# A change to a kernel

A Trainium2 kernel in raw Bass. Each change is traced through the code before it is run; then its result is given, and at the end why.

## The inputs

The reference program's inputs, by name, type and shape:

~~~text
x: float32 [16, 128, 512]
ctx_2048: float32 [16, 128, 512]
mask_BxS2_ik0: int32 [16, 128]
mask_Bx1xSxS2_ff0: float32 [16, 1, 128, 128]
mask_BxS2_bf1: bool [16, 128]
L0_xattn_q_w: float32 [512, 512]
L0_xattn_q_b: float32 [512]
L0_xattn_kv_w: float32 [512, 1024]
L0_xattn_kv_b: float32 [1024]
L0_xattn_out_w: float32 [512, 512]
L0_xattn_out_b: float32 [512]
L0_xattn_postnorm_w: float32 [512]
L0_xattn_mlp_w1: float32 [512, 2048]
L0_xattn_mlp_b1: float32 [2048]
L0_xattn_mlp_w2: float32 [2048, 512]
L0_xattn_mlp_b2: float32 [512]
L1_xattn_Wq: float32 [512, 512]
L1_xattn_bq: float32 [512]
L1_xattn_Wk: float32 [512, 128]
L1_xattn_bk: float32 [128]
L1_xattn_Wv: float32 [512, 128]
L1_xattn_bv: float32 [128]
L1_xattn_Wo: float32 [512, 512]
L1_xattn_bo: float32 [512]
L1_xattn_gamma: float32 [512]
L1_xattn_beta: float32 [512]
L2_xattn_ln1_w: float32 [512]
L2_xattn_ln1_b: float32 [512]
L2_xattn_q_w: float32 [512, 512]
L2_xattn_q_b: float32 [512]
L2_xattn_k_w: float32 [512, 512]
L2_xattn_k_b: float32 [512]
L2_xattn_v_w: float32 [512, 512]
L2_xattn_v_b: float32 [512]
L2_xattn_cproj_w: float32 [512, 512]
L2_xattn_cproj_b: float32 [512]
L2_xattn_ln2_w: float32 [512]
L2_xattn_ln2_b: float32 [512]
L2_xattn_fc_w: float32 [512, 2048]
L2_xattn_fc_b: float32 [2048]
L2_xattn_proj_w: float32 [2048, 512]
L2_xattn_proj_b: float32 [512]
L3_xattn_q_w: float32 [512, 512]
L3_xattn_q_b: float32 [512]
L3_xattn_kv_w: float32 [512, 1024]
L3_xattn_kv_b: float32 [1024]
L3_xattn_out_w: float32 [512, 512]
L3_xattn_out_b: float32 [512]
L3_xattn_postnorm_w: float32 [512]
L3_xattn_mlp_w1: float32 [512, 2048]
L3_xattn_mlp_b1: float32 [2048]
L3_xattn_mlp_w2: float32 [2048, 512]
L3_xattn_mlp_b2: float32 [512]
~~~

## The kernel

This version passes the check below. Parts that the changes do not touch are left out, as marked.

~~~python
from contextlib import ExitStack
import numpy as np
import concourse.bass as bass
from concourse import mybir
ALU = mybir.AluOpType
ACT = mybir.ActivationFunctionType
AX = mybir.AxisListType
F32 = mybir.dt.float32
F32R = mybir.dt.float32r
BF16 = mybir.dt.bfloat16
I32 = mybir.dt.int32
U8 = mybir.dt.uint8
P = 128
B = 16
PAIRS = B // 2
D = 512
FB = D // P
HID = 4 * D
NBLK = HID // P
ROWB = 4
GROUPS = B // ROWB
MASKED = -1e30
KB = 256
LATENT, GQA, CROSS = "latent", "gqa", "cross"
class Layer:
    def __init__(self, n, kind, first_round, first_use, homes, probs, blocks):
        self.n, self.kind = n, kind
        self.b0, self.p0, self.r0, self.u0 = B * n, PAIRS * n, first_round, first_use
        self.per_pair = 2 if kind == CROSS else 4
        self.rounds = PAIRS * self.per_pair
        self.segs = 2 if kind == LATENT else 4
        self.seg = D // self.segs
        self.scale = {LATENT: 1.0 / 32, GQA: 0.25, CROSS: float(np.float32(1.0) / np.sqrt(32).astype(np.float32))}[kind]
        self.eps = 1e-5 if kind == CROSS else 1e-6
        self.homes, self.probs = homes, probs
        self.mlp = kind != GQA
        self.blocks = blocks
    def round(self, p, k):
        return self.r0 + p * self.per_pair + k
    def use(self, p, k):
        return self.u0 + p * self.per_pair + k
    def root(self, b, k=0):
        return {0: b, 1: B + 2 * b + k, 2: 3 * B + b, 3: 4 * B + b}[self.n]
class Mlp:
    def __init__(self, m, y, first_use):
        self.m, self.y, self.g0, self.u0 = m, y, GROUPS * m, first_use
def build(nc, ins, out):
    L = [Layer(0, LATENT, 0, 0, {"k": (0, 1), "v": (2, 3), "q": (4, 5), "o": (6, 7)}, 12,
# ... lines 49 to 54 left out
    M = {0: Mlp(0, L[0], 32), 2: Mlp(1, L[2], 84), 3: Mlp(2, L[3], 120)}
    ctx = ExitStack()
    with ctx:
        def sb(name, shape, dt):
            return ctx.enter_context(nc.sbuf_tensor(name, shape, dt))
        def sem(name):
            return ctx.enter_context(nc.semaphore(name))
        C_KB = 76
        with nc.sbuf_tensor("plain_low", [P, 8 * 2048], F32) as plain_low, \
                nc.sbuf_tensor("plain_high", [P, 8 * 2048], F32) as plain_high, \
                nc.sbuf_tensor("plain_work", [P, C_KB * KB], F32) as plain_work:
# ... lines 66 to 68 left out
        def shaped(v, shape):
            names = "abcd"[:len(shape)]
            if len(shape) == 1:
                return v
            return v.rearrange(f"p ({' '.join(names)}) -> p {' '.join(names)}", **dict(zip(names[1:], shape[1:])))
        def work(t, at_kb, *shape):
            at, n = int(at_kb * KB), int(np.prod(shape))
            return shaped(t[2][:, at:at + n], shape)
        def slots(t, s, *shape):
            at, n = (s % 8) * 2048, int(np.prod(shape))
            return shaped(t[s // 8][:, at:at + n], shape)
        W = [slots(rounded, s, 2048) for s in range(16)]
        XC = work(rounded, 0, 2, FB, 4 * P)
        KT_L = work(rounded, 16, 2, 4, 4 * P)
        KT_G = [work(rounded, 16 + 4 * h, 2, 2, 2 * P) for h in range(2)]
        KT_C = work(rounded, 16, 2, 4, 2 * P)
        QT = work(rounded, 48, 2, 4, 2 * P)
        V_L = [work(plain, 32 + 8 * h, 4, D) for h in range(2)]
        V_C = [work(plain, 32 + 4 * h, 2, D) for h in range(2)]
        V_G = [work(plain, 32 + 2 * h, 8, 2, 32) for h in range(2)]
        x_nat = work(plain, 56, 2, D)
        stage = work(plain, 56, FB, 4 * P)
        qk_mask = work(plain, 60, 2, 2, P)
        hidden = work(plain, 64, 2, D)
        wide_bias = work(plain, 68, D)
# ... lines 94 to 101 left out
        UT = work(rounded, 0, 2, FB, D)
        G = work(rounded, 16, 4, 2, D)
# ... lines 104 to 107 left out
        def prob(y):
            return [slots(plain, y.probs + h, 4, D) for h in range(2)]
        def prob_t(y):
            return work(plain, 36, 4, D) if y.kind == GQA else slots(plain, y.probs + 2, 4, D)
        def heads_t(y):
            return slots(rounded, 15 if y.kind == GQA else y.probs + 3, 2, 2, 4, P)
        ident = sb("ident", [P, P], F32)
        cols = sb("columns", [P, 4, 44], F32)
        ones_row = sb("ones_row", [P, P], BF16)
        neg_max = sb("neg_max", [P, 2, 4, 4], F32)
        row_sum = sb("row_sum", [P, 2, 4, 4], F32)
        inv_sum = sb("inv_sum", [P, 2, 4, 4], F32)
# ... lines 120 to 128 left out
        PS = ctx.enter_context(nc.psum_tensor("banks", [P, 8, D], F32))
        def rows(name):
            return nc.dram_tensor(name, [B, P, D], F32).ap()
# ... lines 132 to 136 left out
        ctx_split = nc.dram_tensor("ctx_split", [PAIRS, P, 2, FB, 2 * P], F32).ap()
        def group_of(t, g):
            return t[ROWB * g:ROWB * (g + 1)].rearrange("r p n -> p r n")
        filled = [sem(f"filled{i}") for i in range(4)]
        evac = [sem(f"evacuated{i}") for i in range(4)]
        s_filled = [sem(f"scores_filled{i}") for i in range(4)]
        s_free = [sem(f"scores_free{i}") for i in range(4)]
        hi_done = sem("hi_done")
        ident_zero, ones_zero, ident_done, consts, cols_loaded = sem("ident_zero"), sem("ones_zero"), sem("ident_done"), sem("consts"), sem("cols_loaded")
        maxed, exped, inverted, normed = sem("maxed"), sem("exped"), sem("inverted"), sem("normed")
        mask_loaded, mask_ready = sem("mask_loaded"), sem("mask_ready")
        qk_loaded = [sem(f"qk_mask_loaded{i}") for i in range(2)]
# ... lines 149 to 165 left out
        def wait(eng, s, value):
            if value > 0:
                eng.wait_ge(s, value)
        ring = {}
        def bank(key):
            return PS[:, 4 + ring[key] % 4, :]
        def begin(pe, key):
            n = len(ring)
            ring[key] = n
            wait(pe, evac[n % 4], n // 4)
            return PS[:, 4 + n % 4, :]
        def filled_by(key):
            return filled[ring[key] % 4]
        def evac_of(key):
            return evac[ring[key] % 4]
        def wait_filled(eng, key):
            eng.wait_ge(filled[ring[key] % 4], ring[key] // 4 + 1)
        def wait_evac(eng, key):
            eng.wait_ge(evac[ring[key] % 4], ring[key] // 4 + 1)
        hi_at = {}
        def hi_count(key):
            hi_at[key] = len(hi_at) + 1
            return 1
        def wait_hi(dve, key):
            dve.wait_ge(hi_done, hi_at[key])
        def col(y, i):
            return cols[:, y.n, i:i + 1]
        def of_round(y, k):
            return (k, 0) if y.kind == CROSS else (k % 2, k // 2)
        def stored_count(gb):
            return 16 * (gb // 2 + 1)
        def h_count(y, b):
            return 16 * ((B * (y.n - 1) + b) // 2 + 1)
        def c_index(y, p):
            return PAIRS * (y.n - 1) + p
        def mask_index(y, p):
            return PAIRS * {0: 0, 2: 1, 3: 2}[y.n] + p
        def aff_index(y, p, i):
            return 2 * p + i
        def v_last(y, p):
            return ("V", y.n, p, {LATENT: 3, GQA: 0, CROSS: 1}[y.kind])
        tile_table, first_tile, count = {}, {}, 0
        def attention_tiles(y):
# ... lines 209 to 214 left out
            for i, name in enumerate("qo" if y.kind == GQA else "kvqo"):
# ... lines 216 to 218 left out
                for f in range(FB):
                    t.append((a[i, f], D, W[hi][:, f * D:(f + 1) * D], W[lo][:, f * D:(f + 1) * D], y.scale if name == "q" else None))
            return t
        def mlp_tiles(y):
            t = []
            a = ins[f"mlp_w{y.n}"]
            for j in range(NBLK):
                s = y.blocks[j]
                t.append((a[j, 0], D, W[s][:, 0:D], W[s][:, D:2 * D], None))
                t.append((a[j, 1], D, W[s][:, 2 * D:3 * D], W[s][:, 3 * D:4 * D], None))
            return t
# ... lines 230 to 234 left out
        def load_tile(sp, key, i):
            n = first_tile[key] + i
            src, width = tile_table[key][i][:2]
            wait(sp, tile_split, n - 1)
            sp.dma_start(raw[:, n % 2, 0:width], src).then_inc(raw_loaded[n % 2], 16)
        def split_tile(pool, key, i):
            n = first_tile[key] + i
            src, width, hi, lo, scale = tile_table[key][i]
            buf = raw[:, n % 2, 0:width]
            pool.wait_ge(raw_loaded[n % 2], 16 * (n // 2 + 1))
            if scale is not None:
                pool.tensor_scalar(buf, buf, scale, 1.0, ALU.mult, ALU.mult).then_inc(raw_scaled, 1)
                pool.wait_ge(raw_scaled, scale_order.index((key, i)) + 1)
            pool.tensor_copy(hi, buf).then_inc(tile_hi, 1)
            pool.wait_ge(tile_hi, n + 1)
            pool.tensor_tensor(lo, buf, hi.bitcast(F32), ALU.subtract).then_inc(tile_split, 1)
        def tiles_ready(pe, key, i):
            pe.wait_ge(tile_split, first_tile[key] + i + 1)
        def three_passes(pe, dst, lhs, rhs, first, last):
            for n, (i, j) in enumerate(((1, 0), (0, 1), (0, 0))):
                mm = pe.matmul(dst, lhs(i), rhs(j), start=first and n == 0, stop=last and n == 2, skip_group_check=True)
            return mm
        def weight(y, name, h, f, lo, hi):
            if name in ("gk", "gv"):
                at = 1024 * h + 256 * f + (P if name == "gv" else 0)
                return W[10][:, at + lo:at + hi]
            return W[y.homes[name][h]][:, f * D + lo:f * D + hi]
        def pe_weights(pe, y, name):
            if y.n == 0 and name != "o":
                pe.wait_ge(head_ready, "kqv".index(name) + 1)
            elif y.kind == GQA:
                tiles_ready(pe, ("a", 1), {"kv": 3, "q": 7, "o": 11}[name])
            else:
                tiles_ready(pe, ("a", y.n), 3 if y.n == 0 else 4 * "kvqo".index(name) + 3)
        def pe_inputs(pe, y, p):
            if y.n == 0:
                pe.wait_ge(xc_ready, p + 1)
                return
            pe.wait_ge(c_loaded, 16 * (c_index(y, p) + 1))
            if y.kind == CROSS:
                pe.wait_ge(aff_split, 2 * p + 2)
            else:
                wait_evac(pe, ("X", y.n, p, 0))
                wait_evac(pe, ("X", y.n, p, 1))
        def pe_turn_x(pe, y, p):
            for i in range(2):
                dst = begin(pe, ("X", y.n, p, i))
                pe.wait_ge(x_loaded[i], 16 * (c_index(y, p) + 1))
                for f in range(FB):
                    mm = pe.transpose(dst[:, f * P:(f + 1) * P], x_nat[:, i, f * P:(f + 1) * P], ident[:, :])
                mm.then_inc(filled_by(("X", y.n, p, i)), 1)
# ... lines 286 to 306 left out
        def pe_queries(pe, y, p, i):
            if p == 0:
                pe_weights(pe, y, "q")
            key = ("Q", y.n, p, i)
            dst = begin(pe, key)
            for j in range(2):
                t = 2 * i + j
                for f in range(FB):
                    mm = three_passes(pe, dst[:, j * 256:j * 256 + 256], lambda h: weight(y, "q", h, f, t * P, t * P + P),
                                      lambda h: XC[:, h, f, 2 * P:4 * P], f == 0, f == FB - 1)
            mm.then_inc(filled_by(key), 1)
# ... lines 318 to 332 left out
        def pe_scores(pe, y, p, k):
            b, s = of_round(y, k)
            u = y.use(p, k)
            n_blk = 4 if y.kind == CROSS else 2
            if y.kind == GQA:
# ... lines 338 to 348 left out
            for i in range(n_blk):
                c = n_blk * s + i
                for r in range(4):
                    if i == 0:
                        wait(pe, s_free[r], u)
                    part = slice(32 * r, 32 * r + 32)
                    if y.kind == LATENT:
                        key_t = lambda h: KT_L[part, h, c, :].rearrange("p (x b n) -> p x b n", x=2, b=2)[:, :, b, :]
                    elif y.kind == GQA:
                        key_t = lambda h: KT_G[p % 2][part, h, :, b * P:(b + 1) * P]
                    else:
                        key_t = lambda h: KT_C[part, h, c, b * P:(b + 1) * P]
                    dst = PS[:, r, i * width:(i + 1) * width]
                    if y.kind != CROSS:
                        dst = dst.rearrange("p (x n) -> p x n", x=2)
                    mm = three_passes(pe, dst, lambda h: QT[part, h, c, b * P:(b + 1) * P], key_t, i == 0, y.kind == GQA and i == n_blk - 1)
                    if y.kind == GQA and i == n_blk - 1:
                        mm.then_inc(s_filled[r], 1)
            if y.kind != GQA:
                pe.wait_ge(mask_ready, mask_index(y, p) + 1)
                for r in range(4):
                    part = slice(32 * r, 32 * r + 32)
                    dst = PS[:, r, :].rearrange("p (i n) -> p i n", i=n_blk)[:, :, 0:P]
                    pe.matmul(dst, ones_row[part, :], mask_row[part, p % 2, b, :].unsqueeze(1).broadcast_to([32, n_blk, P]),
                              start=False, stop=True, skip_group_check=True).then_inc(s_filled[r], 1)
        def pe_turn_probs(pe, y, p, k):
            R = y.round(p, k)
            pr = prob(y)[R % 2]
            for r in range(4):
                key = ("T", R, r)
                dst = begin(pe, key)
                pe.wait_ge(normed, 4 * R + r + 1)
                for t in range(4):
                    mm = pe.transpose(dst[:, t * P:(t + 1) * P], pr[:, r, t * P:(t + 1) * P], ident[:, :])
                mm.then_inc(filled_by(key), 1)
        def pe_attend(pe, y, p, k):
            R = y.round(p, k)
# ... lines 386 to 423 left out
        def pe_turn_u(pe, m, g, f):
            key = ("u", m.g0 + g, f)
            dst = begin(pe, key)
            if f == 0:
                pe.wait_ge(u_loaded, 16 * (m.g0 + g + 1))
            for r in range(ROWB):
                mm = pe.transpose(dst[:, r * P:(r + 1) * P], u_nat[:, r, f * P:(f + 1) * P], ident[:, :])
            mm.then_inc(filled_by(key), 1)
# ... lines 432 to 486 left out
            pe_scores(pe, y, 0, 0)
            pe_queries(pe, y, 0, 1)
            pe_values(pe, y, 0, 0)
            for p in range(PAIRS):
                more = p + 1 < PAIRS
                pe_scores(pe, y, p, 1)
                pe_turn_probs(pe, y, p, 0)
                if more:
                    pe_turn_x(pe, y, p + 1)
                if p:
                    pe_out(pe, y, 2 * p - 1)
                pe_attend(pe, y, p, 0)
                if more:
                    pe_keys(pe, y, p + 1, 0)
                pe_scores(pe, y, p, 2)
                pe_turn_probs(pe, y, p, 1)
                if more:
                    pe_queries(pe, y, p + 1, 0)
                pe_attend(pe, y, p, 1)
                pe_scores(pe, y, p, 3)
                pe_turn_probs(pe, y, p, 2)
                if more:
                    pe_values(pe, y, p + 1, 0)
                pe_attend(pe, y, p, 2)
                if more:
                    pe_scores(pe, y, p + 1, 0)
                pe_turn_probs(pe, y, p, 3)
                pe_out(pe, y, 2 * p)
                pe_attend(pe, y, p, 3)
                if more:
                    pe_queries(pe, y, p + 1, 1)
            pe_out(pe, y, B - 1)
        def pe_cross(pe, y):
            pe_turn_x(pe, y, 0)
            for i in range(2):
                pe_keys(pe, y, 0, i)
            for i in range(2):
                pe_queries(pe, y, 0, i)
            pe_scores(pe, y, 0, 0)
            for i in range(2):
                pe_values(pe, y, 0, i)
            for p in range(PAIRS):
                more = p + 1 < PAIRS
                pe_scores(pe, y, p, 1)
                pe_turn_probs(pe, y, p, 0)
                if more:
                    pe_turn_x(pe, y, p + 1)
                pe_attend(pe, y, p, 0)
                if more:
                    for i in range(2):
                        pe_keys(pe, y, p + 1, i)
                    for i in range(2):
                        pe_queries(pe, y, p + 1, i)
                else:
                    for f in range(FB):
                        pe_turn_u(pe, M[y.n], 0, f)
                if p:
                    pe_out(pe, y, 2 * p - 1)
                if more:
                    pe_scores(pe, y, p + 1, 0)
                pe_turn_probs(pe, y, p, 1)
                pe_out(pe, y, 2 * p)
                pe_attend(pe, y, p, 1)
                if more:
                    for i in range(2):
                        pe_values(pe, y, p + 1, i)
            pe_out(pe, y, B - 1)
        def pe_mlp(pe, m):
            y = m.y
            def up(g, j):
                if j == 0:
                    for f in range(FB):
                        if y.kind == CROSS:
                            pe.wait_ge(aff_split, 2 * PAIRS + FB * g + f + 1)
                        else:
                            wait_evac(pe, ("u", m.g0 + g, f))
                if g == 0:
                    tiles_ready(pe, ("m", y.n), 2 * j)
                key = ("h", m.g0 + g, j)
                dst = begin(pe, key)
                home = W[y.blocks[j]]
                for f in range(FB):
                    mm = three_passes(pe, dst, lambda h: home[:, h * D + f * P:h * D + (f + 1) * P], lambda h: UT[:, h, f, :],
                                      f == 0, f == FB - 1)
                mm.then_inc(filled_by(key), 1)
            def down(g, j):
                if g == 0:
                    tiles_ready(pe, ("m", y.n), 2 * j + 1)
                pe.wait_ge(g_ready, (m.g0 + g) * NBLK + j + 1)
                home = W[y.blocks[j]]
                for r in range(ROWB):
                    if j == 0:
                        wait(pe, s_free[r], m.u0 + g)
                    mm = three_passes(pe, PS[:, r, :], lambda h: G[:, j % 4, h, r * P:(r + 1) * P],
                                      lambda h: home[:, (2 + h) * D:(3 + h) * D], j == 0, j == NBLK - 1)
                    if j == NBLK - 1:
                        mm.then_inc(s_filled[r], 1)
                if j < NBLK - 1:
                    mm.then_inc(down_done, 1)
            for g in range(GROUPS):
                for j in range(NBLK):
                    up(g, j)
                    if j >= 2:
                        down(g, j - 2)
                if g + 1 < GROUPS:
                    for f in range(FB):
                        pe_turn_u(pe, m, g + 1, f)
                elif y.n < 3:
                    pe_turn_x(pe, L[y.n + 1], 0)
                down(g, NBLK - 2)
                down(g, NBLK - 1)
        def act_copy(act, key, dst):
            wait_filled(act, key)
            act.activation(dst, bank(key), ACT.Copy).then_inc(evac_of(key), 1)
        def act_probs(act, y, p, k, r):
            R = y.round(p, k)
            act_copy(act, ("T", R, r), prob_t(y)[:, r, :])
        def act_exp(act, y, p, k, r):
            R = y.round(p, k)
            pr = prob(y)[R % 2]
            act.wait_ge(maxed, 4 * R + r + 1)
            for g in range(y.segs):
                part = slice(g * y.seg, (g + 1) * y.seg)
                src = pr[:, r, part] if y.kind == GQA else PS[:, r, part]
                last = act.activation(pr[:, r, part], src, ACT.Exp, bias=neg_max[:, R % 2, r, g:g + 1],
                                      accum_out=row_sum[:, R % 2, r, g:g + 1])
            last.then_inc(exped if y.kind == GQA else s_free[r], 1)
        def act_heads(act, y, p, k):
            R = y.round(p, k)
            b, s = of_round(y, k)
            key = ("O", R)
            ot = heads_t(y)
            n_blk = 4 if y.kind == CROSS else 2
            wait_filled(act, key)
            for i in range(n_blk):
                c = n_blk * s + i
                last = act.activation(ot[:, b, 0, c, :], bank(key)[:, i * P:(i + 1) * P], ACT.Identity, bias=col(y, 8 + c))
            last.then_inc(hi_done, hi_count(key))
        def act_keys(act, y, p, i):
            key = ("K", y.n, p, i)
            wait_filled(act, key)
            if y.kind == LATENT:
                act.activation(KT_L[:, 0, i, :], bank(key), ACT.Identity, bias=col(y, 4 + i)).then_inc(hi_done, hi_count(key))
            elif y.kind == GQA:
                act.activation(k_sum, bank(key)[:, 0:2 * P], ACT.Identity, bias=col(y, 4)).then_inc(k_summed, 1)
                act.wait_ge(k_summed, p + 1)
                act.activation(KT_G[p % 2][:, 0, 0, :], k_sum, ACT.Copy, scale=even[:, 0:1])
                act.activation(KT_G[p % 2][:, 0, 1, :], k_sum, ACT.Copy, scale=odd[:, 0:1]).then_inc(hi_done, hi_count(key))
            else:
                for j in range(2):
                    t = 2 * i + j
                    last = act.activation(KT_C[:, 0, t, :], bank(key)[:, j * 256:j * 256 + 256], ACT.Identity, bias=col(y, 4 + t))
                last.then_inc(hi_done, hi_count(key))
        def act_queries(act, y, p, i):
            key = ("Q", y.n, p, i)
            wait_filled(act, key)
            for j in range(2):
                t = 2 * i + j
                last = act.activation(QT[:, 0, t, :], bank(key)[:, j * 256:j * 256 + 256], ACT.Identity, bias=col(y, t))
            last.then_inc(hi_done, hi_count(key))
        def act_values(act, y, p, i):
            key = ("V", y.n, p, i)
            if y.kind == GQA:
                if p == 0:
                    act.wait_ge(v_zeroed, 1)
                wait_filled(act, key)
                src = bank(key)[:, 0:2 * P].rearrange("p (x e d) -> p x e d", e=2, d=16)
                act.activation(V_G[p % 2][:, :, 0, 0:16], src[:, :, 0, :], ACT.Copy)
                act.activation(V_G[p % 2][:, :, 1, 16:32], src[:, :, 1, :], ACT.Copy).then_inc(evac_of(key), 1)
            else:
                if y.n == 3 and p == 0:
                    act.wait_ge(m_stored, 64 * (M[2].g0 + GROUPS))
                act_copy(act, key, (V_L if y.kind == LATENT else V_C)[p % 2][:, i, :])
        def act_x(act, y, p, i):
            key = ("X", y.n, p, i)
            wait_filled(act, key)
            if y.kind == CROSS:
                wait(act, aff_split, 2 * p + i - 1)
                for f in range(FB):
                    last = act.activation(affine[:, i, f * P:(f + 1) * P], bank(key)[:, f * P:(f + 1) * P], ACT.Identity,
                                          bias=col(y, 24 + f), scale=col(y, 20 + f))
                last.then_inc(evac_of(key), 1)
            else:
                act.activation(XC[:, 0, :, 2 * P + i * P:2 * P + (i + 1) * P], bank(key).rearrange("p (f n) -> p f n", f=FB),
                               ACT.Copy).then_inc(hi_done, hi_count(key))
        def act_stage(act, p):
            act.wait_ge(stage_loaded, 16 * (p + 1))
            if p:
                wait_filled(act, ("V", 0, p - 1, 3))
                act.wait_ge(ctx_stored, 16 * p)
            for f in range(0, FB, 2):
                act.activation(XC[:, 0, f:f + 2, :], stage[:, f:f + 2, :], ACT.Copy).then_inc(xc_hi, 1)
        def act_turn_u(act, m, g, f):
            key, y = ("u", m.g0 + g, f), m.y
            wait_filled(act, key)
            if y.kind == CROSS:
                wait(act, aff_split, 2 * PAIRS + FB * g + f - 1)
                act.activation(affine[:, f % 2, :], bank(key), ACT.Identity, bias=col(y, 16 + f), scale=col(y, 12 + f)).then_inc(evac_of(key), 1)
            else:
                act.activation(UT[:, 0, f, :], bank(key), ACT.Copy, scale=col(y, 12 + f)).then_inc(hi_done, hi_count(key))
        def act_round(act, y, p, k, turned, between):
            if turned:
                act_probs(act, y, *turned, 0)
            if k is not None:
                act_exp(act, y, p, k, 0)
            if turned:
                act_probs(act, y, *turned, 2)
            if k is not None:
                act_exp(act, y, p, k, 1)
            between()
            if k is not None:
                act_exp(act, y, p, k, 2)
                act_exp(act, y, p, k, 3)
        def nothing():
            pass
        def act_latent(act, y):
            if y.n == 0:
                act.wait_ge(consts, N_CONSTS)
                act_stage(act, 0)
                for i, name in enumerate("kqv"):
                    act.wait_ge(head_loaded[name], 16)
                    act.activation(W[y.homes[name][0]], head_w[name], ACT.Copy, scale=y.scale if name == "q" else 1.0).then_inc(head_hi, 1)
            act_keys(act, y, 0, 0)
            act_keys(act, y, 0, 1)
            act_queries(act, y, 0, 0)
            act_round(act, y, 0, 0, None, nothing)
            act_keys(act, y, 0, 2)
            act_keys(act, y, 0, 3)
            act_queries(act, y, 0, 1)
            act_values(act, y, 0, 0)
            act_values(act, y, 0, 2)
            for p in range(PAIRS):
                more = p + 1 < PAIRS
                def inputs():
                    if more and y.n:
                        act_x(act, y, p + 1, 0)
                        act_x(act, y, p + 1, 1)
                    elif more:
                        act_stage(act, p + 1)
                act_round(act, y, p, 1, (p, 0), inputs)
                act_heads(act, y, p, 0)
                if more:
                    act_keys(act, y, p + 1, 0)
                    act_keys(act, y, p + 1, 1)
                act_round(act, y, p, 2, (p, 1), nothing)
                if more:
                    act_queries(act, y, p + 1, 0)
                else:
                    act_turn_u(act, M[y.n], 0, 0)
                    act_turn_u(act, M[y.n], 0, 1)
                act_heads(act, y, p, 1)
                if more:
                    act_values(act, y, p + 1, 0)
                act_round(act, y, p, 3, (p, 2), nothing)
                if more:
                    act_keys(act, y, p + 1, 2)
                else:
                    act_turn_u(act, M[y.n], 0, 2)
                    act_turn_u(act, M[y.n], 0, 3)
                act_heads(act, y, p, 2)
                if more:
                    act_keys(act, y, p + 1, 3)
                act_round(act, y, p + 1, 0 if more else None, (p, 3), nothing)
                act_heads(act, y, p, 3)
                if more:
                    act_queries(act, y, p + 1, 1)
                    act_values(act, y, p + 1, 2)
        def act_gqa(act, y):
            act_keys(act, y, 0, 0)
            act_queries(act, y, 0, 0)
            act_round(act, y, 0, 0, None, nothing)
            act_queries(act, y, 0, 1)
            act_values(act, y, 0, 0)
            act.wait_ge(m_stored, 64 * GROUPS)
            for p in range(PAIRS):
                more = p + 1 < PAIRS
                def inputs():
                    if more:
                        act_x(act, y, p + 1, 0)
                        act_x(act, y, p + 1, 1)
                act_round(act, y, p, 1, (p, 0), inputs)
                act_heads(act, y, p, 0)
                if more:
                    act_keys(act, y, p + 1, 0)
                act_round(act, y, p, 2, (p, 1), nothing)
                if more:
                    act_queries(act, y, p + 1, 0)
                act_heads(act, y, p, 1)
                act_round(act, y, p, 3, (p, 2), nothing)
                if more:
                    act_values(act, y, p + 1, 0)
                act_heads(act, y, p, 2)
                act_round(act, y, p + 1, 0 if more else None, (p, 3), nothing)
                act_heads(act, y, p, 3)
                if more:
                    act_queries(act, y, p + 1, 1)
        def act_cross(act, y):
            act_x(act, y, 0, 0)
            act_x(act, y, 0, 1)
            for i in range(2):
                act_keys(act, y, 0, i)
            for i in range(2):
                act_queries(act, y, 0, i)
            act_round(act, y, 0, 0, None, nothing)
            act_values(act, y, 0, 0)
            for p in range(PAIRS):
                more = p + 1 < PAIRS
                def inputs():
                    if more:
                        act_x(act, y, p + 1, 0)
                        act_x(act, y, p + 1, 1)
                act_round(act, y, p, 1, (p, 0), inputs)
                act_heads(act, y, p, 0)
                if more:
                    for i in range(2):
                        act_keys(act, y, p + 1, i)
                    for i in range(2):
                        act_queries(act, y, p + 1, i)
                else:
                    for f in range(FB):
                        act_turn_u(act, M[y.n], 0, f)
                act_round(act, y, p + 1, 0 if more else None, (p, 1), nothing)
                act_heads(act, y, p, 1)
                if more:
                    act_values(act, y, p + 1, 0)
        def act_mlp(act, m):
            y = m.y
            for g in range(GROUPS):
                for j in range(NBLK):
                    key = ("h", m.g0 + g, j)
                    wait_filled(act, key)
                    wait(act, g_ready, (m.g0 + g) * NBLK + j - 1)
                    act.activation(gelu[:, j % 2, :], bank(key), ACT.Gelu_apprx_tanh, bias=col(y, 28 + j)).then_inc(evac_of(key), 1)
                if g + 1 < GROUPS:
                    for f in range(FB):
                        act_turn_u(act, m, g + 1, f)
                elif y.n < 3:
                    act_x(act, L[y.n + 1], 0, 0)
                    act_x(act, L[y.n + 1], 0, 1)
        def dve_max(dve, y, p, k, r):
            R, u = y.round(p, k), y.use(p, k)
            dve.wait_ge(s_filled[r], u + 1)
            src = PS[:, r, :]
            if y.kind == GQA:
                pr = prob(y)[R % 2]
                b = of_round(y, k)[0]
                if k == 0 and r == 0:
                    dve.wait_ge(qk_loaded[p % 2], 16 * (p // 2 + 1))
                dve.tensor_tensor(pr[:, r, :].rearrange("p (u n) -> p u n", u=4), src.rearrange("p (u n) -> p u n", u=4),
                                  qk_mask[:, p % 2, b, :].unsqueeze(1).broadcast_to([P, 4, P]), ALU.add).then_inc(s_free[r], 1)
                dve.wait_ge(s_free[r], u + 1)
                src = pr[:, r, :]
            dve.tensor_reduce(neg_max[:, R % 2, r, 0:y.segs], src.rearrange("p (g n) -> p g n", g=y.segs), AX.X, ALU.max,
                              negate=True).then_inc(maxed, 1)
        def dve_copy(dve, key, dst):
            wait_filled(dve, key)
            dve.tensor_copy(dst, bank(key)).then_inc(evac_of(key), 1)
        def dve_probs(dve, y, p, k, r):
            dve_copy(dve, ("T", y.round(p, k), r), prob_t(y)[:, r, :])
        def dve_invert(dve, y, p, k):
            R, u = y.round(p, k), y.use(p, k)
            for half in range(2):
                for r in (2 * half, 2 * half + 1):
                    if y.kind == GQA:
                        dve.wait_ge(exped, 4 * (R - y.r0) + r + 1)
                    else:
                        dve.wait_ge(s_free[r], u + 1)
                dve.reciprocal(inv_sum[:, R % 2, 2 * half:2 * half + 2, 0:y.segs],
                               row_sum[:, R % 2, 2 * half:2 * half + 2, 0:y.segs]).then_inc(inverted, 1)
        def dve_round(dve, y, p, k, turned, between):
            if k is not None:
                dve_max(dve, y, p, k, 0)
                dve_max(dve, y, p, k, 1)
            if turned:
                dve_probs(dve, y, *turned, 1)
            if k is not None:
                dve_max(dve, y, p, k, 2)
                dve_max(dve, y, p, k, 3)
            if turned:
                dve_probs(dve, y, *turned, 3)
            between()
            if k is not None:
                dve_invert(dve, y, p, k)
        def dve_heads(dve, y, p, k):
            R = y.round(p, k)
            b, s = of_round(y, k)
            key = ("O", R)
            ot = heads_t(y)
            n_blk = 4 if y.kind == CROSS else 2
            wait_hi(dve, key)
            for i in range(n_blk):
                c = n_blk * s + i
                last = dve.scalar_tensor_tensor(out=ot[:, b, 1, c, :], in0=bank(key)[:, i * P:(i + 1) * P], scalar=col(y, 8 + c),
                                                in1=ot[:, b, 0, c, :].bitcast(F32), op0=ALU.add, op1=ALU.subtract)
            last.then_inc(evac_of(key), 1)
        def dve_keys(dve, y, p, i):
            key = ("K", y.n, p, i)
            wait_hi(dve, key)
            if y.kind == LATENT:
                dve.scalar_tensor_tensor(out=KT_L[:, 1, i, :], in0=bank(key), scalar=col(y, 4 + i), in1=KT_L[:, 0, i, :].bitcast(F32),
                                         op0=ALU.add, op1=ALU.subtract).then_inc(evac_of(key), 1)
            elif y.kind == GQA:
                for e, keep in enumerate((even, odd)):
                    last = dve.scalar_tensor_tensor(out=KT_G[p % 2][:, 1, e, :], in0=k_sum, scalar=keep[:, 0:1],
                                                    in1=KT_G[p % 2][:, 0, e, :].bitcast(F32), op0=ALU.mult, op1=ALU.subtract)
                last.then_inc(evac_of(key), 1)
            else:
                for j in range(2):
                    t = 2 * i + j
                    last = dve.scalar_tensor_tensor(out=KT_C[:, 1, t, :], in0=bank(key)[:, j * 256:j * 256 + 256], scalar=col(y, 4 + t),
                                                    in1=KT_C[:, 0, t, :].bitcast(F32), op0=ALU.add, op1=ALU.subtract)
                last.then_inc(evac_of(key), 1)
        def dve_queries(dve, y, p, i):
            key = ("Q", y.n, p, i)
            wait_hi(dve, key)
            for j in range(2):
                t = 2 * i + j
                last = dve.scalar_tensor_tensor(out=QT[:, 1, t, :], in0=bank(key)[:, j * 256:j * 256 + 256], scalar=col(y, t),
                                                in1=QT[:, 0, t, :].bitcast(F32), op0=ALU.add, op1=ALU.subtract)
            last.then_inc(evac_of(key), 1)
        def dve_values(dve, y, p, i):
            if y.n == 3 and p == 0:
                dve.wait_ge(m_stored, 64 * (M[2].g0 + GROUPS))
            dve_copy(dve, ("V", y.n, p, i), (V_L if y.kind == LATENT else V_C)[p % 2][:, i, :])
        def dve_x(dve, y, p, i):
            key = ("X", y.n, p, i)
            at = 2 * P + i * P
            if y.kind == CROSS:
                wait_evac(dve, key)
                four = affine[:, i, :].rearrange("p (f n) -> p f n", f=FB)
                dve.tensor_copy(XC[:, 0, :, at:at + P], four).then_inc(aff_hi, 1)
                dve.wait_ge(aff_hi, 2 * p + i + 1)
                dve.tensor_tensor(XC[:, 1, :, at:at + P], four, XC[:, 0, :, at:at + P].bitcast(F32), ALU.subtract).then_inc(aff_split, 1)
            else:
                wait_hi(dve, key)
                dve.tensor_tensor(XC[:, 1, :, at:at + P], bank(key).rearrange("p (f n) -> p f n", f=FB),
                                  XC[:, 0, :, at:at + P].bitcast(F32), ALU.subtract).then_inc(evac_of(key), 1)
        def dve_stage(dve, p):
            for f in range(0, FB, 2):
                dve.wait_ge(xc_hi, 2 * p + f // 2 + 1)
                last = dve.tensor_tensor(XC[:, 1, f:f + 2, :], stage[:, f:f + 2, :], XC[:, 0, f:f + 2, :].bitcast(F32), ALU.subtract)
            last.then_inc(xc_ready, 1)
        def dve_turn_u(dve, m, g, f):
            key, y = ("u", m.g0 + g, f), m.y
            if y.kind == CROSS:
                k = 2 * PAIRS + FB * g + f
                wait_evac(dve, key)
                dve.tensor_copy(UT[:, 0, f, :], affine[:, f % 2, :]).then_inc(aff_hi, 1)
                dve.wait_ge(aff_hi, k + 1)
                dve.tensor_tensor(UT[:, 1, f, :], affine[:, f % 2, :], UT[:, 0, f, :].bitcast(F32), ALU.subtract).then_inc(aff_split, 1)
            else:
                wait_hi(dve, key)
                dve.scalar_tensor_tensor(out=UT[:, 1, f, :], in0=bank(key), scalar=col(y, 12 + f), in1=UT[:, 0, f, :].bitcast(F32),
                                         op0=ALU.mult, op1=ALU.subtract).then_inc(evac_of(key), 1)
        def dve_mask(dve, y, p):
            m = mask_index(y, p)
            dve.wait_ge(mask_loaded, 16 * (m + 1))
            src = mask_u8 if y.kind == CROSS else mask_i32
            dve.tensor_scalar(mask_row[:, p % 2].rearrange("p b n -> p (b n)"), src, 0.0, MASKED, ALU.is_equal, ALU.mult).then_inc(mask_ready, 1)
        def dve_moments(dve, y, b, k=0):
            rt = y.root(b, k)
            i = rt % 2
            wait(dve, rooted, rt - 1)
            dve.bn_stats(stats[:, i, :], hidden[:, b % 2, :]).then_inc(bn_done, 1)
            dve.wait_ge(bn_done, rt + 1)
            dve.bn_aggr(moments[:, i, :], stats[:, i, :]).then_inc(aggr_done, 1)
            dve.wait_ge(aggr_done, rt + 1)
            if y.kind == LATENT:
                dve.scalar_tensor_tensor(out=spread[:, i:i + 1], in0=moments[:, i, 0:1], scalar=moments[:, i, 0:1], in1=moments[:, i, 1:2],
                                         op0=ALU.mult, op1=ALU.add).then_inc(moments_ready, 1)
            else:
                dve.tensor_scalar(neg_mean[:, i:i + 1], moments[:, i, 0:1], -1.0, None, ALU.mult)
                dve.tensor_copy(spread[:, i:i + 1], moments[:, i, 1:2]).then_inc(moments_ready, 1)
        def dve_out(dve, y, b):
            key = ("out", y.n, b)
            wait_filled(dve, key)
            dve.wait_ge(biased, y.b0 + b + 1)
            dve.tensor_tensor(hidden[:, b % 2, :], bank(key), hidden[:, b % 2, :], ALU.add).then_inc(evac_of(key), 1)
            wait_evac(dve, key)
            dve_moments(dve, y, b)
        def dve_again(dve, y, b):
            dve.wait_ge(norm_ready, b + 1)
            dve_moments(dve, y, b, 1)
        def dve_latent(dve, y):
            if y.n == 0:
                dve_stage(dve, 0)
                for i, name in enumerate("kqv"):
                    hi, lo = y.homes[name]
                    dve.wait_ge(head_hi, i + 1)
                    dve.scalar_tensor_tensor(out=W[lo], in0=head_w[name], scalar=y.scale if name == "q" else 1.0, in1=W[hi].bitcast(F32),
                                             op0=ALU.mult, op1=ALU.subtract).then_inc(head_ready, 1)
            dve_mask(dve, y, 0)
# ... lines 979 to 988 left out
                def inputs():
                    if more and y.n:
                        dve_x(dve, y, p + 1, 0)
                        dve_x(dve, y, p + 1, 1)
                    elif more:
                        dve_stage(dve, p + 1)
# ... lines 995 to 1034 left out
                def inputs():
                    if more:
                        dve_x(dve, y, p + 1, 0)
                        dve_x(dve, y, p + 1, 1)
# ... lines 1039 to 1073 left out
                def inputs():
                    if more:
                        dve_x(dve, y, p + 1, 0)
                        dve_x(dve, y, p + 1, 1)
# ... lines 1078 to 1094 left out
        def dve_mlp(dve, m):
            y = m.y
            for g in range(GROUPS):
# ... lines 1098 to 1119 left out
                for r in range(ROWB):
                    dve.wait_ge(s_filled[r], m.u0 + g + 1)
                    dve.tensor_tensor(res[:, r, :], PS[:, r, :], res[:, r, :], ALU.add).then_inc(s_free[r], 1)
        def pool_norm(pool, y, p, k):
            R = y.round(p, k)
            pr = prob(y)[R % 2]
            for r in range(4):
                if r % 2 == 0:
                    pool.wait_ge(inverted, 2 * R + r // 2 + 1)
                for g in range(y.segs):
                    part = pr[:, r, g * y.seg:(g + 1) * y.seg]
                    last = pool.tensor_scalar(part, part, inv_sum[:, R % 2, r, g:g + 1], 1.0, ALU.mult, ALU.mult)
                last.then_inc(normed, 1)
        def pool_bias(pool, y, b):
            if b == 0:
                pool.wait_ge(bias_loaded, 16 * ({0: 0, 1: 2, 2: 3, 3: 5}[y.n] + 1))
            pool.wait_ge(hidden_loaded[b % 2], stored_count(y.b0 + b))
            h = hidden[:, b % 2, :]
            pool.tensor_tensor(h, h, wide_bias, ALU.add).then_inc(biased, 1)
        def pool_rstd(pool, rt, eps):
            i = rt % 2
            pool.wait_ge(moments_ready, rt + 1)
            pool.tensor_scalar(spread_eps[:, i:i + 1], spread[:, i:i + 1], eps, 1.0, ALU.add, ALU.mult).then_inc(eps_done, 1)
            pool.wait_ge(eps_done, rt + 1)
            pool.tensor_tensor(rstd[:, i:i + 1], spread_eps[:, i:i + 1], minus_half[:, :], ALU.pow).then_inc(rstd_done, 1)
            pool.wait_ge(rstd_done, rt + 1)
        def pool_root(pool, y, b):
# ... lines 1147 to 1154 left out
            pool.wait_ge(u_stored[b % 2], stored_count(y.b0 + b - 2))
            pool.tensor_scalar(u, h, neg_mean[:, i:i + 1], rstd[:, i:i + 1], ALU.add, ALU.mult).then_inc(rooted, 1)
            if y.kind == GQA:
                if b == 0:
# ... lines 1159 to 1161 left out
                pool.wait_ge(scaled, b + 1)
                pool.tensor_tensor(h, u, beta, ALU.add).then_inc(norm_ready, 1)
        def pool_again(pool, y, b):
            rt = y.root(b, 1)
            i = rt % 2
            pool_rstd(pool, rt, L[2].eps)
            pool.tensor_scalar(unit_g[:, b % 2, :], hidden[:, b % 2, :], neg_mean[:, i:i + 1], rstd[:, i:i + 1],
                               ALU.add, ALU.mult).then_inc(rooted, 1)
        def pool_mlp_tiles(pool, y, lo, hi):
            for i in range(lo, hi):
                if i == 8:
                    wait_filled(pool, v_last(y, PAIRS - 1))
                if i == 20:
                    wait_filled(pool, ("T", y.round(PAIRS - 1, y.per_pair - 1), 3))
                if i == 24:
                    wait_filled(pool, ("O", y.round(PAIRS - 1, y.per_pair - 1)))
                if i == 26:
                    wait_filled(pool, ("out", y.n, B - 1))
                split_tile(pool, ("m", y.n), i)
# ... lines 1181 to 1252 left out
        def pool_mlp(pool, m):
            y = m.y
            pool.wait_ge(bias_loaded, 16 * ({0: 1, 2: 4, 3: 6}[y.n] + 1))
            for g in range(GROUPS):
                gg = m.g0 + g
                pool.wait_ge(res_loaded, 16 * (gg + 1))
                for r in range(ROWB):
                    last = pool.tensor_tensor(res[:, r, :], res[:, r, :], wide_bias, ALU.add)
                last.then_inc(res_biased, 1)
            base = (m.g0 + GROUPS - 1) * (NBLK - 1)
            if y.n == 0:
# ... lines 1264 to 1274 left out
        def sp_mask(sp, y, p):
            m = mask_index(y, p)
            wait(sp, mask_ready, m)
            src, dst = (ins["mask_BxS2_bf1"], mask_u8) if y.kind == CROSS else (ins["mask_BxS2_ik0"], mask_i32)
            sp.dma_start(dst[0:P:32, :], src[2 * p:2 * p + 2].rearrange("b n -> (b n)").unsqueeze(0).broadcast_to([4, 2 * P])).then_inc(mask_loaded, 16)
        def sp_qk_mask(sp, p):
            sp.dma_start(qk_mask[:, p % 2], ins["mask_Bx1xSxS2_ff0"][2 * p:2 * p + 2].rearrange("b o q k -> (o q) b k")).then_inc(qk_loaded[p % 2], 16)
        def sp_x(sp, y, p):
            for i in range(2):
                sp.dma_start(x_nat[:, i, :], q_of[y.n][2 * p + i]).then_inc(x_loaded[i], 16)
        def sp_c(sp, y, p):
            sp.dma_start(XC[:, :, :, 0:2 * P].bitcast(F32), ctx_split[p]).then_inc(c_loaded, 16)
        def sp_stage(sp, p):
            sp.dma_start(stage, ins["inputs_t"][p]).then_inc(stage_loaded, 16)
        def sp_hidden(sp, y, b):
            sp.dma_start(hidden[:, b % 2, :], x_of[y.n][b]).then_inc(hidden_loaded[b % 2], 16)
        def sp_wide(sp, name):
            sp.dma_start(wide_bias, ins[name].rearrange("(a n) -> a n", a=1).broadcast_to([P, D])).then_inc(bias_loaded, 16)
        def sp_store_u(sp, y, b):
            if y.kind == LATENT:
                sp.wait_ge(rooted, y.root(b) + 1)
                sp.dma_start(u_of[y.n][b], hidden[:, b % 2, :]).then_inc(u_stored[b % 2], 16)
            elif y.kind == GQA:
                sp.wait_ge(rooted, y.root(b, 1) + 1)
                sp.dma_start(u_of[y.n][b], unit_g[:, b % 2, :]).then_inc(u_stored[b % 2], 16)
            else:
                sp.wait_ge(rooted, y.root(b) + 1)
                sp.dma_start(u_of[y.n][b], unit_c[:, b % 2, :]).then_inc(u_stored[b % 2], 16)
        def sp_store_h(sp, y, b):
            if y.kind == GQA:
                sp.wait_ge(norm_ready, b + 1)
                sp.dma_start(x_of[2][b], hidden[:, b % 2, :]).then_inc(h_stored[b % 2], 16)
            else:
                sp.wait_ge(rooted, y.root(b) + 1)
                sp.dma_start(r_of[2][b], hidden[:, b % 2, :]).then_inc(h_stored[b % 2], 16)
        def sp_next_hidden(sp, y, b):
            if y.kind != LATENT:
                sp.wait_ge(h_stored[b % 2], h_count(y, b - 2))
            if y.kind == GQA:
                sp.wait_ge(rooted, y.root(b - 2, 1) + 1)
            if y.kind == LATENT:
                sp.wait_ge(u_stored[b % 2], stored_count(y.b0 + b - 2))
            sp_hidden(sp, y, b)
        def sp_first_rows(sp, y):
            m = M[y.n]
            if y.n == 0:
                sp.wait_ge(xc_ready, PAIRS)
            else:
                wait_filled(sp, ("X", y.n, PAIRS - 1, 1))
            sp.wait_ge(u_stored[0], stored_count(y.b0 + 2))
            sp.wait_ge(u_stored[1], stored_count(y.b0 + 3))
            sp.dma_start(u_nat, group_of(u_of[y.n], 0)).then_inc(u_loaded, 16)
        def sp_first_res(sp, y):
            wait_filled(sp, ("O", y.round(PAIRS - 1, 1) if y.kind == CROSS else y.round(PAIRS - 2, 3)))
            if y.kind == CROSS:
                sp.wait_ge(h_stored[0], h_count(y, 2))
                sp.wait_ge(h_stored[1], h_count(y, 3))
            sp.dma_start(res, group_of(r_of[y.n], 0)).then_inc(res_loaded, 16)
# ... lines 1333 to 1372 left out
        def sp_gqa(sp, y):
            sp.wait_ge(s_filled[3], M[0].u0 + GROUPS)
            for t, name in ((gamma, "gamma"), (beta, "beta")):
                sp.dma_start(t, ins[f"L1_xattn_{name}"].rearrange("(a n) -> a n", a=1).broadcast_to([P, D])).then_inc(gb_loaded, 16)
            for p in range(PAIRS):
                more, far = p + 1 < PAIRS, p + 2 < PAIRS
                if more:
                    wait_filled(sp, v_last(y, p))
                    sp_c(sp, y, p + 1)
                    if p:
                        sp.wait_ge(s_free[3], y.use(p - 1, 3) + 1)
                    sp_qk_mask(sp, p + 1)
                load_tile(sp, ("a", 2), 2 * p)
# ... lines 1386 to 1397 left out
        def sp_gqa_tail(sp, y):
            for b in (B - 2, B - 1):
                sp_store_h(sp, y, b)
                sp_store_u(sp, y, b)
# ... lines 1402 to 1459 left out
        def sp_mlp(sp, m):
            y = m.y
            def next_rows(g):
                wait_filled(sp, ("u", m.g0 + g - 1, FB - 1))
                for b in (ROWB * g + 2, ROWB * g + 3):
                    sp.wait_ge(u_stored[b % 2], stored_count(y.b0 + b))
                sp.dma_start(u_nat, group_of(u_of[y.n], g)).then_inc(u_loaded, 16)
            def next_res(g):
                sp.wait_ge(m_stored, 64 * (m.g0 + g))
                sp.dma_start(res, group_of(r_of[y.n], g)).then_inc(res_loaded, 16)
            def store(g):
                for r in range(ROWB):
                    sp.wait_ge(s_free[r], m.u0 + g + 1)
                    sp.dma_start(y_of[y.n][ROWB * g + r], res[:, r, :]).then_inc(m_stored, 16)
            def before_next(z):
# ... lines 1475 to 1507 left out
        N_CONSTS = 4 + 2 + 2 + 1
        block = ctx.enter_context(nc.Block())
        @block.tensor
        def _(pe):
            pe.wait_ge(consts, N_CONSTS)
            pe_latent(pe, L[0])
            pe_mlp(pe, M[0])
            pe_gqa(pe, L[1])
            pe_cross(pe, L[2])
            pe_mlp(pe, M[2])
            pe_latent(pe, L[3])
            pe_mlp(pe, M[3])
        @block.scalar
        def _(act):
            act_latent(act, L[0])
            act_mlp(act, M[0])
            act_gqa(act, L[1])
            act_cross(act, L[2])
            act_mlp(act, M[2])
            act_latent(act, L[3])
            act_mlp(act, M[3])
        @block.vector
        def _(dve):
# ... lines 1531 to 1533 left out
            for r in range(4):
                last = dve.memset(ones_row[32 * r:32 * r + 1, :], 1.0)
            last.then_inc(consts, 1)
            dve.wait_ge(cols_loaded, 16)
            for y in L:
                dve.tensor_scalar(cols[:, y.n, 0:4], cols[:, y.n, 0:4], y.scale, None, ALU.mult).then_inc(consts, 1)
            dve.wait_ge(ident_done, 1)
            groups = ident[:, :].rearrange("p (g two d) -> p g two d", two=2, d=16)
            dve.tensor_reduce(even[:, :], groups[:, :, 0, :], AX.XY, ALU.add).then_inc(consts, 1)
            dve.tensor_reduce(odd[:, :], groups[:, :, 1, :], AX.XY, ALU.add).then_inc(consts, 1)
            dve.wait_ge(consts, N_CONSTS)
            dve_latent(dve, L[0])
# ... lines 1546 to 1597 left out
def laid_out(inputs):
# ... lines 1599 to 1605 left out
    def put(n, at, v):
        v = v.reshape(-1, P).T
        columns[:, n, at:at + v.shape[1]] = v
    def blocks(w):
        return w.reshape(FB, P, -1)
    def grouped(w):
        return np.ascontiguousarray(w.reshape(-1, 8, 4, 16).transpose(0, 2, 1, 3)).reshape(-1, D)
    for n in (0, 1, 2, 3):
        p = f"L{n}_xattn_"
        if n == 1:
# ... lines 1616 to 1619 left out
            put(n, 8, np.tile(a[p + "bv"], 4))
# ... lines 1621 to 1643 left out
def kernel(**inputs):
    import concourse.bacc as _bacc
    from concourse.bass_utils import run_bass_kernel_spmd as _run
    nc = _bacc.Bacc("TRN2", target_bir_lowering=False, num_devices=1)
    arrays = laid_out(inputs)
    ins = {n: nc.dram_tensor(n, a.shape, mybir.dt.from_np(a.dtype), kind="ExternalInput").ap() for n, a in arrays.items()}
    out = nc.dram_tensor("out", (B, P, D), F32, kind="ExternalOutput").ap()
    build(nc, ins, out)
    r = _run(nc, [arrays], core_ids=[0])
    return r.results[0]["out"]
~~~

## The check

Each version is built for the chip and then run in the instruction-level simulator with its race detector on. The run must end, and the outputs must be finite and agree with the reference within bounds. A version can fail by a data race, a semaphore race, a deadlock, NaN or inf, wrong values, a read of memory that it has not written, or a refusal by the build. The simulator fills memory that was never written with NaN and refuses most reads of bytes that still belong to an earlier tile. The race detector takes semaphore waits and drains, with what follows from them, as order. Queue order serves between TensorE's matmuls and transposes, except in the row-tile case below; on another engine it does not order a compute instruction's write after an earlier compute instruction's read, whatever the distance. It also counts as data races, when nothing orders them, two engines on one PSUM bank and 32-partition quadrant, reads included; two matmuls from different row tiles of one tiling mode into one bank and quadrant; and two Pool instructions in which different Q7 cores both read or both write the same 16 partitions, the cores being counted from each operand's start partition. A wait on an engine's compute instruction covers its earlier compute instructions. Most reads of SBUF or PSUM bytes last written under another tensor's name are refused, padding included.

## Change 1, to the kernel above

~~~diff
--- before.py
+++ after.py
@@ -604,11 +604,15 @@
         def act_exp(act, y, p, k, r):
             R = y.round(p, k)
             pr = prob(y)[R % 2]
-            act.wait_ge(maxed, 4 * R + r + 1)
+            if y.kind == GQA:
+                act.wait_ge(s_free[r], y.use(p, k) + 1)
+            else:
+                act.wait_ge(maxed, 4 * (R if y.n == 0 else R - L[1].rounds) + r + 1)
             for g in range(y.segs):
                 part = slice(g * y.seg, (g + 1) * y.seg)
-                src = pr[:, r, part] if y.kind == GQA else PS[:, r, part]
-                last = act.activation(pr[:, r, part], src, ACT.Exp, bias=neg_max[:, R % 2, r, g:g + 1],
+                gqa = y.kind == GQA
+                last = act.activation(pr[:, r, part], pr[:, r, part] if gqa else PS[:, r, part], ACT.Exp, scale=-1.0 if gqa else 1.0,
+                                      bias=neg_max[:, R % 2, r, g:g + 1],
                                       accum_out=row_sum[:, R % 2, r, g:g + 1])
             last.then_inc(exped if y.kind == GQA else s_free[r], 1)
         def act_heads(act, y, p, k):
@@ -832,10 +836,12 @@
                 b = of_round(y, k)[0]
                 if k == 0 and r == 0:
                     dve.wait_ge(qk_loaded[p % 2], 16 * (p // 2 + 1))
-                dve.tensor_tensor(pr[:, r, :].rearrange("p (u n) -> p u n", u=4), src.rearrange("p (u n) -> p u n", u=4),
-                                  qk_mask[:, p % 2, b, :].unsqueeze(1).broadcast_to([P, 4, P]), ALU.add).then_inc(s_free[r], 1)
-                dve.wait_ge(s_free[r], u + 1)
-                src = pr[:, r, :]
+                for g in range(4):
+                    part = slice(g * P, (g + 1) * P)
+                    last = dve.tensor_tensor_reduce(pr[:, r, part], src[:, part], qk_mask[:, p % 2, b, :], -1.0, 3.0e38, ALU.add, ALU.min,
+                                                    accum_out=neg_max[:, R % 2, r, g:g + 1])
+                last.then_inc(s_free[r], 1)
+                return
             dve.tensor_reduce(neg_max[:, R % 2, r, 0:y.segs], src.rearrange("p (g n) -> p g n", g=y.segs), AX.X, ALU.max,
                               negate=True).then_inc(maxed, 1)
         def dve_copy(dve, key, dst):
~~~

### Trace

1. The diff by hunk.
 - `act_exp`, wait: GQA waits `s_free[r]` at `use+1`. The other kinds wait `maxed`, less `L[1].rounds` for layers 2 and 3.
 - `act_exp`, activation: GQA gets `scale=-1.0`. Source `pr` or PSUM bank r, bias `neg_max` and output `row_sum` are as before.
 - `dve_max`, GQA: one `tensor_tensor` plus a self-wait and a `tensor_reduce` become four `tensor_tensor_reduce` on 128 columns each. They write `pr` and `neg_max[..., g]`. The last one increments `s_free[r]`, and a `return` skips the `maxed` increment.

2. `maxed` counts. Layer 0 has 8*4 = 32 rounds, giving 128 increments. GQA now gives none. Its rounds are 32 to 63, since PAIRS*4 = 32. Cross starts at R = 64 if rounds are consecutive; that constructor line is left out, but the passing code's waits on `4 * R + r + 1` required exactly that numbering.
 - Layer 0, first: R=0, r=0 waits 1. Last: R=31, r=3 waits 128.
 - Layer 2, first: 4*(64-32)+0+1 = 129, which is the first increment after 128. Last: R=79, r=3 waits 4*47+4 = 192.
 - Layer 3, first: R=80 waits 193. Last: R=111 waits 4*79+4 = 320.
 The total is 128+64+128 = 320, so no wait lies beyond the increments and none is met a round early. No other printed line waits on `maxed`.

3. `s_free[r]` counts. Layer 0 contributes 32 increments by ScalarE, and MLP 0 contributes 4 by VectorE (`M[0]` has first use 32). GQA's first use is therefore 36. With 32 uses it ends at 68, cross adds 16 to reach 84, which equals `M[2]`'s first use, so the numbers agree. First GQA trip: ScalarE waits 37, and the VectorE increment takes 36 to 37. Middle trip p=4, k=0: use 52, wait 53. Last trip: use 67, wait 68.

4. Could ScalarE's wait at 37 be met by another increment? In GQA `act_exp` increments `exped`, so only VectorE raises `s_free[r]`. The preceding four increments are VectorE's own `res` additions, ahead in its queue. ScalarE's 32 were completed before MLP 0's bank writes, since `down` waits `s_free[r]` at `m.u0 + g` = 32. At the return to cross, ScalarE increments for use 68 only after `maxed` 129, a later VectorE instruction. PE also starts that bank only after `wait(pe, s_free[r], 68)`. A unique increment meets each value.

5. Deadlock is the next question. For GQA round R, VectorE waits `s_filled[r]`, issues four instructions and increments. ScalarE needs only that increment. The removed VectorE self-wait guarded solely `tensor_reduce` reading `pr`; that read is gone, because `in0` is PSUM. `dve_invert` still waits `exped`, which `act_exp` still raises once per r. No new cycle arises.

6. Does one increment cover all four slices? It sits on g=3 and the check says a wait on an engine's compute instruction covers its earlier compute instructions. The operands do not chain between g values: columns 0:128, 128:256, 256:384, 384:512 of `pr` and scalars 0 to 3 of `neg_max`. The Trainium skill, on VectorE, describes an accumulator output as a second instruction that reads the accumulator out. The completion increment belongs to the whole operation issued by the builder, so `neg_max[...,3]` is covered, provided the builder places it there; nothing printed suggests otherwise.

7. Reuse of `neg_max[:, R % 2]`. Round R=34 overwrites what ScalarE read in round 32. VectorE's `dve_invert` for rounds 32 and 33 comes first and waits `exped` for each r, which follows the reading activation. At the entry, R=32 against R=30: `dve_invert` there waited `s_free[r]` raised by the exponential. At the exit, R=64 against 62: again `exped`. Ordered.

8. Reuse of `row_sum`. ScalarE at R overwrites what reciprocal R-2 read. The former cover was `maxed`; the new cover is `s_free[r]` by VectorE, placed at the same queue position after invert R-2. The removed wait takes no order with it.

9. Reuse of `pr`. The write happens where `tensor_tensor` wrote before. PE's transposes of round R-2 were filled and VectorE evacuated r=1 and r=3 of them; PE completes in program order, so a wait on ("T", R-2, 3) covers all four reads. ScalarE's in-place exponential now follows the VectorE write through `s_free[r]`, and no VectorE read of `pr` remains to collide with.

10. Bank r and the mask. PE's next score write waits `s_free[r]` at u, raised after the g=3 read, so earlier slices are finished. ScalarE does not read PSUM here. `sp_qk_mask(p+1)` waits `s_free[3]` at `use(p-1,3)+1`; VectorE reads the slot of p-1 in r order, with r=3 last in the round, so all 16 slices per round are covered. `qk_loaded` is awaited at k=0, r=0 before the first.

11. Arithmetic. Argument order reads as scale -1.0, seed 3.0e38, op0 add, op1 min. Then `pr` = -(s+m), and the running min of that is -max(s+m), which is what `negate=True` gave. ScalarE computes exp(-1*(-(s+m)) - max), the same as before, since the Trainium skill on ScalarE gives `func(scale * in + bias)`. Is the min taken after the scale? Likely so, since a min over unscaled sums would not give -max(s+m). The skill does not state this operation's scale order. A row whose every key is masked near -3.4e38 would yield the seed instead of its value and a zero sum; mask contents are not printed, and any unmasked key or a mask of -1e30 size removes the case.

12. Legality. `in0` is a PSUM slice [128,128] and `in1` is SBUF, so there is only one PSUM tensor input, as the Trainium skill on PSUM requires. All are fp32, starting at partition 0; output and accumulator are in SBUF. `y.segs` = 4 and `seg` = 128 match the slices. The new scale is an immediate. The `src[:, part]` slice has the same shape as the mask row, so no broadcast is needed.

13. Weighing. Counters, slot reuse and bank order all close. The riskiest new access is ScalarE's read of `neg_max[..., g]` and `pr` under `s_free[r]`, closed by `last.then_inc(s_free[r], 1)` on the fourth slice. What remains is the scale and seed semantics of the fused operation, then builder support. The forecast is that the version passes.

Verdict before the run: it passes the check (chance of passing: 80 in 100).

### Result

The version passed the check. It also gave the right result on a Trainium2 chip.

## Why change 1 passed

A near version deadlocked:

~~~text
DeadlockException: Deadlock detected!
simulate(): machine quiescent with 77 timeline(s) still parked — deadlock:
  core 0 I-21657: parked on SemWait { wait: SyncWait { sync_type: semaphore, id: 102, ant_name: Some("filled2"), wait_mode: sem_ge_imm, wait_value: Some(86), wait_reg: None }, receive_overhead_ns: 8 }
  core 0 I-26018: parked on SemWait { wait: SyncWait { sync_type: semaphore, id: 108, ant_name: Some("scores_filled0"), wait_mode: sem_ge_imm, wait_value: Some(38), wait_reg: None }, receive_overhead_ns: 7 }
[cut]
~~~

From that version to this one:

~~~diff
--- before.py
+++ after.py
@@ -605,5 +605,8 @@
             R = y.round(p, k)
             pr = prob(y)[R % 2]
-            act.wait_ge(maxed, 4 * R + r + 1)
+            if y.kind == GQA:
+                act.wait_ge(s_free[r], y.use(p, k) + 1)
+            else:
+                act.wait_ge(maxed, 4 * (R if y.n == 0 else R - L[1].rounds) + r + 1)
             for g in range(y.segs):
                 part = slice(g * y.seg, (g + 1) * y.seg)
@@ -838,5 +841,5 @@
                     last = dve.tensor_tensor_reduce(pr[:, r, part], src[:, part], qk_mask[:, p % 2, b, :], -1.0, 3.0e38, ALU.add, ALU.min,
                                                     accum_out=neg_max[:, R % 2, r, g:g + 1])
-                last.then_inc(maxed, 1)
+                last.then_inc(s_free[r], 1)
                 return
             dve.tensor_reduce(neg_max[:, R % 2, r, 0:y.segs], src.rearrange("p (g n) -> p g n", g=y.segs), AX.X, ALU.max,
~~~

The easy place to break is the double duty of `s_free[r]`. In GQA it tells TensorE that bank r may be refilled, and now it also tells ScalarE that `pr` and `neg_max` are ready. The line that keeps this right is `last.then_inc(s_free[r], 1)` on the fourth `tensor_tensor_reduce`. It covers the three earlier slices, because the check's rule is that a wait on a compute instruction covers its engine's earlier compute instructions.

The near version had `last.then_inc(maxed, 1)` there, and no GQA line raised `s_free[r]`. Layer 0 gives 32 and MLP 0 gives 4, so `s_free[r]` stopped at 36. Use 36 passes `wait(pe, s_free[r], u)`; use 37 never does. VectorE then waits for `u + 1` = 38 on the scores, which is the message's `scores_filled0`, `wait_value: Some(38)`. The printed part does not name TensorE's own wait, so that link is likely. The cause of the `filled2` wait is not shown.

Moving the increment takes GQA's 128 increments off `maxed`. The new wait subtracts `L[1].rounds` = 32 rounds for later layers, so cross starts at 129 and layer 3 ends at 320, equal to 128 + 64 + 128. The rule comes from the code: each semaphore's increments must reach the values of its waits.

The trace in hindsight. The forecast was right. Steps 2, 3 and 5 decided it, with step 6 for the four slices: `maxed` recounts to 320, and the GQA waits on `s_free[r]` run from 37 to 68. Step 2's round numbering rested on left-out constructor lines; the near message's 38 fits use 37 and so the first use of 36. Step 11 took the scale, seed and min order from the arguments, and step 6 assumed that the increment follows the accumulator write. The correct results in the simulator and on the chip settle the builder's acceptance; the increment's place is supported by the race detector's pass. A row masked near -3.4e38 was not run as far as shown.

To carry over. When fused instructions replace a pair that signalled two semaphores, list every waiter of each semaphore, keep the one that frees the bank, and recount the later waits on the one that loses increments.
